# TensorE warm-up matmuls around the first attention groups, and a new order of score and value matmuls within a step

A Trainium2 kernel in raw Bass, reviewed for correctness before it was run.

## The reference

~~~python
import numpy as np
import jax
import jax.numpy as jnp
def _softmax(x, axis=-1):
    return jax.nn.softmax(x, axis=axis)
def _gelu(x):
    return jax.nn.gelu(x, approximate=True)
def _silu(x):
    return jax.nn.silu(x)
def _sigmoid(x):
    return jax.nn.sigmoid(x)
def _layernorm(x, axis=-1, eps=1e-05):
    m = jnp.mean(x, axis=axis, keepdims=True)
    v = jnp.var(x, axis=axis, keepdims=True)
    return (x - m) / jnp.sqrt(v + eps)
def _scatter_add(tgt, idx, src, axis=0):
    return tgt.at[idx].add(src)
def _segment_sum(src, seg, n):
    return jax.ops.segment_sum(src, seg, n)
kernel_name = 'mk_adaln_d1_jaxref_r8_61d2ea'
def setup_inputs(seed: int=0):
    np.random.seed(seed)
    _w = jnp.asarray
    def _L0_attn_setup():
        import jax, jax.numpy as jnp
        import numpy as np
        NUM_HEAD = 16
        D_Q = 64
        D_KV = 64
        ROPE_BASE = 10000.0
        def _cos_sin(seq_len, dim):
            pos = jnp.arange(seq_len, dtype=jnp.float32)[:, None]
            ids = jnp.arange(dim // 2, dtype=jnp.float32)
            theta = ROPE_BASE ** (-2.0 * ids) / (dim // 2)
            r = pos * theta[None, :]
            return (jnp.cos(r), jnp.sin(r))
        def _rope(x, cos, sin):
            b, s, d = x.shape
            xv = x.reshape(b, s, d // 2, 2)
            x0, x1 = (xv[..., 0], xv[..., 1])
            out = jnp.stack([x0 * cos - x1 * sin, x1 * cos + x0 * sin], axis=-1)
            return out.reshape(b, s, d)
        key = jax.random.key(seed)
        ks = jax.random.split(key, 10)
        d_model, d_q, d_kv = (128, D_Q, D_KV)
        b, s = (2, 256)
        w = lambda k, i, o: jax.random.normal(k, (i, o), dtype=jnp.float32) * 0.02
        return {'x': jax.random.normal(ks[0], (b, s, d_model), dtype=jnp.float32), 'Wd_q_w': w(ks[1], d_model, d_q), 'Wd_q_b': jnp.zeros((d_q,), jnp.float32), 'Wu_q_w': w(ks[2], d_q, d_model), 'Wu_q_b': jnp.zeros((d_model,), jnp.float32), 'Wq_r_w': w(ks[3], d_q, d_model), 'Wq_r_b': jnp.zeros((d_model,), jnp.float32), 'Wk_r_w': w(ks[4], d_model, d_model), 'Wk_r_b': jnp.zeros((d_model,), jnp.float32), 'Wd_kv_w': w(ks[5], d_model, d_kv), 'Wd_kv_b': jnp.zeros((d_kv,), jnp.float32), 'Wu_k_w': w(ks[6], d_kv, d_model), 'Wu_k_b': jnp.zeros((d_model,), jnp.float32), 'Wu_v_w': w(ks[7], d_kv, d_model), 'Wu_v_b': jnp.zeros((d_model,), jnp.float32), 'Wo_w': w(ks[8], d_model, d_model), 'Wo_b': jnp.zeros((d_model,), jnp.float32)}
    _L0_attn_in = _L0_attn_setup()
    def _L0_ffn_setup():
        import jax, jax.numpy as jnp
        import numpy as np
        B, L, H, E, FF, C = (4, 256, 128, 8, 512, 2)
        key = jax.random.key(seed)
        ks = jax.random.split(key, 6)
        s = 0.02
        return {'x': jax.random.normal(ks[0], (B, L, H), dtype=jnp.float32), 'Wg': jax.random.normal(ks[1], (H, E), dtype=jnp.float32) * s, 'W1': jax.random.normal(ks[2], (E, H, FF), dtype=jnp.float32) * s, 'b1': jnp.zeros((E, FF), dtype=jnp.float32), 'W2': jax.random.normal(ks[3], (E, FF, H), dtype=jnp.float32) * s, 'b2': jnp.zeros((E, H), dtype=jnp.float32)}
    _L0_ffn_in = _L0_ffn_setup()
    _L0_c = _w((lambda *s: np.random.randn(*s).astype(np.float32) * 0.05)(4, 128))
    _L0_wmod = _w((lambda *s: np.random.randn(*s).astype(np.float32) * 0.05)(128, 6 * 128) * 128 ** (-0.5))
    _d = {'L0_attn_x': _L0_attn_in['x'], 'L0_attn_Wd_q_w': _L0_attn_in['Wd_q_w'], 'L0_attn_Wd_q_b': _L0_attn_in['Wd_q_b'], 'L0_attn_Wu_q_w': _L0_attn_in['Wu_q_w'], 'L0_attn_Wu_q_b': _L0_attn_in['Wu_q_b'], 'L0_attn_Wq_r_w': _L0_attn_in['Wq_r_w'], 'L0_attn_Wq_r_b': _L0_attn_in['Wq_r_b'], 'L0_attn_Wk_r_w': _L0_attn_in['Wk_r_w'], 'L0_attn_Wk_r_b': _L0_attn_in['Wk_r_b'], 'L0_attn_Wd_kv_w': _L0_attn_in['Wd_kv_w'], 'L0_attn_Wd_kv_b': _L0_attn_in['Wd_kv_b'], 'L0_attn_Wu_k_w': _L0_attn_in['Wu_k_w'], 'L0_attn_Wu_k_b': _L0_attn_in['Wu_k_b'], 'L0_attn_Wu_v_w': _L0_attn_in['Wu_v_w'], 'L0_attn_Wu_v_b': _L0_attn_in['Wu_v_b'], 'L0_attn_Wo_w': _L0_attn_in['Wo_w'], 'L0_attn_Wo_b': _L0_attn_in['Wo_b'], 'L0_ffn_Wg': _L0_ffn_in['Wg'], 'L0_ffn_W1': _L0_ffn_in['W1'], 'L0_ffn_b1': _L0_ffn_in['b1'], 'L0_ffn_W2': _L0_ffn_in['W2'], 'L0_ffn_b2': _L0_ffn_in['b2'], 'L0_c': _L0_c, 'L0_wmod': _L0_wmod}
    _x0 = _d['L0_attn_x']
    _d['L0_attn_x'] = jax.random.normal(jax.random.fold_in(jax.random.key(seed), 1), (4, 512, 128), dtype=_x0.dtype)
    del _x0
    return _d
def reference(L0_attn_x, L0_attn_Wd_q_w, L0_attn_Wd_q_b, L0_attn_Wu_q_w, L0_attn_Wu_q_b, L0_attn_Wq_r_w, L0_attn_Wq_r_b, L0_attn_Wk_r_w, L0_attn_Wk_r_b, L0_attn_Wd_kv_w, L0_attn_Wd_kv_b, L0_attn_Wu_k_w, L0_attn_Wu_k_b, L0_attn_Wu_v_w, L0_attn_Wu_v_b, L0_attn_Wo_w, L0_attn_Wo_b, L0_ffn_Wg, L0_ffn_W1, L0_ffn_b1, L0_ffn_W2, L0_ffn_b2, L0_c, L0_wmod):
    def _L0_attn_ref(x, Wd_q_w, Wd_q_b, Wu_q_w, Wu_q_b, Wq_r_w, Wq_r_b, Wk_r_w, Wk_r_b, Wd_kv_w, Wd_kv_b, Wu_k_w, Wu_k_b, Wu_v_w, Wu_v_b, Wo_w, Wo_b):
        import jax, jax.numpy as jnp
        import numpy as np
        NUM_HEAD = 16
        D_Q = 64
        D_KV = 64
        ROPE_BASE = 10000.0
        def _cos_sin(seq_len, dim):
            pos = jnp.arange(seq_len, dtype=jnp.float32)[:, None]
            ids = jnp.arange(dim // 2, dtype=jnp.float32)
            theta = ROPE_BASE ** (-2.0 * ids) / (dim // 2)
            r = pos * theta[None, :]
            return (jnp.cos(r), jnp.sin(r))
        def _rope(x, cos, sin):
            b, s, d = x.shape
            xv = x.reshape(b, s, d // 2, 2)
            x0, x1 = (xv[..., 0], xv[..., 1])
            out = jnp.stack([x0 * cos - x1 * sin, x1 * cos + x0 * sin], axis=-1)
            return out.reshape(b, s, d)
        b, s, d_model = x.shape
        h = NUM_HEAD
        hd = d_model // h
        scale = jnp.sqrt(jnp.float32(h + D_KV + D_Q))
        def heads(t):
            return t.reshape(b, s, h, hd).transpose(0, 2, 1, 3)
        cos, sin = _cos_sin(s, d_model)
        ct_q = x @ Wd_q_w + Wd_q_b
        qt_c = heads(ct_q @ Wu_q_w + Wu_q_b)
        qt_r = heads(_rope(ct_q @ Wq_r_w + Wq_r_b, cos, sin))
        query = qt_c + qt_r
        ct_kv = x @ Wd_kv_w + Wd_kv_b
        kt_c = heads(ct_kv @ Wu_k_w + Wu_k_b)
        kt_r = heads(_rope(x @ Wk_r_w + Wk_r_b, cos, sin))
        key = kt_c + kt_r
        value = heads(ct_kv @ Wu_v_w + Wu_v_b)
        attn = jnp.einsum('bhqd,bhkd->bhqk', query, key) / scale
        attn = jax.nn.softmax(attn, axis=-1)
        out = jnp.einsum('bhqk,bhkd->bhqd', attn, value)
        out = out.transpose(0, 2, 1, 3).reshape(b, s, d_model)
        return out @ Wo_w + Wo_b
    def _L0_ffn_ref(x, Wg, W1, b1, W2, b2):
        import jax, jax.numpy as jnp
        import numpy as np
        B, L, H, E, FF, C = (4, 256, 128, 8, 512, 2)
        b, l, h = x.shape
        e = Wg.shape[1]
        n = b * l
        k = min(max(int(n * C / e), 1), n)
        xt = x.reshape(n, h)
        S = jax.nn.sigmoid(xt @ Wg).T
        G, I = jax.lax.top_k(S, k)
        ex = xt[I]
        hid = jax.nn.gelu(jnp.einsum('ekh,ehf->ekf', ex, W1) + b1[:, None, :], approximate=False)
        out = (jnp.einsum('ekf,efh->ekh', hid, W2) + b2[:, None, :]) * G[..., None]
        new_x = jnp.zeros_like(xt).at[I.reshape(-1)].add(out.reshape(-1, h))
        return new_x.reshape(b, l, h)
    x = L0_attn_x
    mod = (_silu(L0_c) @ L0_wmod).reshape(L0_c.shape[0], 6, 1, -1)
    sa, ca, ga, sb, cb, gb = (mod[:, 0], mod[:, 1], mod[:, 2], mod[:, 3], mod[:, 4], mod[:, 5])
    ga = (2 * (ga >= 0) - 1) * jnp.maximum(jnp.abs(ga), 0.25)
    gb = (2 * (gb >= 0) - 1) * jnp.maximum(jnp.abs(gb), 0.25)
    h = _layernorm(x, axis=-1) * (1 + ca) + sa
    x = x + ga * _L0_attn_ref(h, L0_attn_Wd_q_w, L0_attn_Wd_q_b, L0_attn_Wu_q_w, L0_attn_Wu_q_b, L0_attn_Wq_r_w, L0_attn_Wq_r_b, L0_attn_Wk_r_w, L0_attn_Wk_r_b, L0_attn_Wd_kv_w, L0_attn_Wd_kv_b, L0_attn_Wu_k_w, L0_attn_Wu_k_b, L0_attn_Wu_v_w, L0_attn_Wu_v_b, L0_attn_Wo_w, L0_attn_Wo_b)
    h = _layernorm(x, axis=-1) * (1 + cb) + sb
    x = x + gb * _L0_ffn_ref(h, L0_ffn_Wg, L0_ffn_W1, L0_ffn_b1, L0_ffn_W2, L0_ffn_b2)
    return x
_drawn_inputs = setup_inputs
def setup_inputs(seed=0):
    import zlib
    import numpy as np
    out = dict(_drawn_inputs(seed))
    spreads = {'L0_attn_Wd_q_b': (0.0, 0.8),
     'L0_attn_Wu_q_b': (0.0, 0.8),
     'L0_attn_Wq_r_b': (0.0, 0.8),
     'L0_attn_Wk_r_b': (0.0, 0.8),
     'L0_attn_Wd_kv_b': (0.0, 0.8),
     'L0_attn_Wu_k_b': (0.0, 0.8),
     'L0_attn_Wu_v_b': (0.0, 0.8),
     'L0_attn_Wo_b': (0.0, 0.314),
     'L0_ffn_b1': (0.0, 0.8),
     'L0_ffn_b2': (0.0, 0.404)}
    factors = {'L0_attn_Wd_q_w': 8.0,
     'L0_attn_Wu_q_w': 8.0,
     'L0_attn_Wq_r_w': 8.0,
     'L0_attn_Wk_r_w': 8.0,
     'L0_attn_Wd_kv_w': 8.0,
     'L0_attn_Wu_k_w': 8.0,
     'L0_attn_Wu_v_w': 8.0,
     'L0_attn_Wo_w': 8.0,
     'L0_ffn_Wg': 2.796,
     'L0_ffn_W1': 5.222,
     'L0_ffn_W2': 4.752}
    for name, (base, spread) in spreads.items():
        noise = np.random.default_rng([zlib.crc32(name.encode()), seed]).standard_normal(out[name].shape)
        drawn = base * np.exp(spread * noise) if base else spread * noise
        out[name] = jnp.asarray(drawn.astype(out[name].dtype))
    for name, factor in factors.items():
        out[name] = (out[name] * factor).astype(out[name].dtype)
    return out
~~~

## The kernel before

This version passed the check below.

Parts that the change does not touch are left out, as marked.

~~~python
import numpy as np
import concourse.bass as bass
from concourse import mybir
from contextlib import ExitStack
NB, L, D = 4, 512, 128
NT = NB * L
NH, HD = 16, 8
DC = 64
TC = L // 128
NS = NB * NH // 4
NE, FF, CAP = 8, 512, 2
TOP = NT * CAP // NE
FC = FF // 128
SC = TOP // 128
SCALE = 1.0 / 12.0
EPS = 1e-5
PART_Q = [0, 0, 0, 1, 1, 2]
PART_K = [1, 0, 2, 0, 1, 0]
PR = 8 * len(PART_Q)
HW = D + NE + D
ROUNDS = 15
EXACT = 10
EXP_BANKS = [(4, 5)[n] if n < 2 else (4, 5, 7)[(n + 1) % 3] for n in range(2 * 2 * TC)]
TURN_BANKS, LAST_TURN = (0, 2), 7
CHUNKS, SLOT_BANK = ((0, 2), (2, NE)), (2, 6)
M_GA, M_SB, M_CB, M_GB = range(4)
def build(nc, t, out):
    fp32, bf16, fp16, i32 = mybir.dt.float32, mybir.dt.bfloat16, mybir.dt.float16, mybir.dt.int32
    ACT = mybir.ActivationFunctionType
    ALU = mybir.AluOpType
    AX = mybir.AxisListType
    ds = bass.ds
    qs_dram = nc.dram_tensor("q_parts", [NB, len(PART_Q), 2, HD, 8, L], bf16, kind="Internal").ap()
    ks_dram = nc.dram_tensor("k_parts", [NB, len(PART_Q), 2, HD, 8, L], bf16, kind="Internal").ap()
    rows_dram = nc.dram_tensor("rows", [NT, HW], fp32, kind="Internal").ap()
    ctx = ExitStack()
    with ctx:
        def sb(name, shape, dt=fp32):
            return ctx.enter_context(nc.sbuf_tensor(name, shape, dt))
        def sem(name):
            return ctx.enter_context(nc.semaphore(name))
        X = sb("X", [128, NB * TC, D])
        cT = sb("cT", [D, NB])
        wmod = sb("wmod", [D, 6 * D])
        w_x = sb("w_x", [D, 3 * D])
        w_ct = sb("w_ct", [128, 5 * D])
# ... lines 47 to 53 left out
        wg_wide = sb("wg_wide", [D, 15 + 128])
        ident = sb("ident", [128, 128])
        se = sb("se", [D, 4, NB])
        modcol = sb("modcol", [D, 4, NB])
# ... lines 58 to 66 left out
        MQ, EK, MK, EQ = (sb(n, [128, 2, 2, L], bf16) for n in ("MQ", "EK", "MK", "EQ"))
# ... lines 68 to 71 left out
        PT = big[:, :].rearrange("p (u j c q) -> p u j c q", u=2, j=4, c=TC)
        VA = sb("VA", [128, 2, TC, 4, 32])
# ... lines 74 to 108 left out
        NSEG = 128 // NE
        NSEG_ACT = 13
# ... lines 111 to 131 left out
        ps = ctx.enter_context(nc.psum_tensor("ps", [128, 8, 512], fp32))
# ... lines 133 to 179 left out
        def _(sp):
            sp.dma_start(cT[:], t["cT"]).then_inc(l_c, 16)
            sp.dma_start(wmod[:], t["wmod"]).then_inc(l_c, 16)
            sp.dma_start(ident[:], t["ident"]).then_inc(l_id, 16)
            for b in range(NB):
                sp.dma_start(X[:, b * TC:(b + 1) * TC, :],
# ... lines 186 to 199 left out
            def store_parts(b, u):
                for buf, dram, order, done, w in ((kp, ks_dram, PART_K, s_kl, w_k),
# ... lines 202 to 204 left out
                    for p in range(3):
                        at = [j for j in range(len(order)) if order[j] == p]
                        step = at[1] - at[0] if len(at) > 1 else 1
                        sp.dma_start(
                            places[:, at[0]:at[-1] + 1:step, :],
                            buf[:, u, p, :].unsqueeze(1).to_broadcast([128, len(at), L])).then_inc(w[u], 16)
            def load_group(s, kbuf, qbuf, slot, done):
# ... lines 212 to 219 left out
            def load_max(s, slot):
                sp.wait_ge(s_parts, s + 1)
                for half in range(2):
                    for p in range(3):
                        r = 64 * half + PR + p
                        sp.dma_start(EQ[r:r + 1, slot].rearrange("p i q -> p (i q)"),
                                     mxp[8 * half:8 * half + 8, slot, p, :]).then_inc(l_e[slot], 16)
            def step(s, u, more_max=True, more=True):
                if more_max:
                    sp.wait_ge(s_mx, 8 * (s + 2))
# ... lines 230 to 248 left out
            for u in range(2):
                sp.wait_ge(w_k[u], 16 + 96)
                sp.wait_ge(w_q[u], 16 + 96)
            step(0, 0)
            step(1, 1)
            with sp.Fori(1, NS // 2 - 2) as it:
                step(it * 2, 0)
                step(it * 2 + 1, 1)
            step(12, 0)
            step(13, 1, more_max=False)
            step(14, 0, more_max=False)
            sp.wait_ge(s_gate, 2)
            for b in range(NB):
# ... lines 262 to 288 left out
        def _(pool):
# ... lines 290 to 309 left out
            def rotate_q(b):
                pool.wait_ge(s_qt, b + 2)
                nc.gpsimd.tensor_tensor(qad[:], qcs[:], qss[:], ALU.add).then_inc(s_qad, 1)
            def parts_q(b, u, more=True):
                pool.wait_ge(s_qad, b + 2)
                pool.wait_ge(s_u, b + 2)
# ... lines 316 to 327 left out
            parts_q(NB - 2, 0)
            parts_q(NB - 1, 1, more=False)
            pool.wait_ge(s_prep, 2)
            def values(s, u):
# ... lines 332 to 422 left out
        def _(act):
# ... lines 424 to 472 left out
            def gates_out(b):
                act.wait_ge(s_gl, b + 1)
                cols = slice(b * TC * NE, (b + 1) * TC * NE)
                nc.scalar.activation(ge[:, cols], ps[:, 1, cols], ACT.Exp, scale=-1.0).then_inc(s_ge, 1)
            def step(s, u, prev=True, more_max=True, last=False, banks=EXP_BANKS):
                for n in range(16):
                    if n == 0 and prev:
                        out_copy(s - 2)
                    if n == 2 and more_max:
# ... lines 482 to 489 left out
                    act.wait_ge(s_sc, 16 * s + n + 1)
                    nc.scalar.activation(PT[:, u, 2 * i + half, kc, :], ps[:, banks[n], :], ACT.Exp,
                                         scale=SCALE).then_inc(s_ex, 1)
            max_out(0)
            max_out(1)
            step(0, 0, prev=False, more_max=False)
            step(1, 1, prev=False)
            with act.Fori(1, NS // 2 - 1) as it:
                step(it * 2, 0)
                step(it * 2 + 1, 1)
            step(14, 0, banks=(4, 5) * 8)
            step(15, 1, more_max=False, last=True, banks=(4, 5) * 8)
            out_copy(15)
            gates_out(2)
# ... lines 504 to 535 left out
        def _(dve):
# ... lines 537 to 600 left out
            def rotate_k(b):
# ... lines 602 to 604 left out
                nc.vector.scalar_tensor_tensor(out=kss[:], in0=ps[:, 3, :], scalar=bcol[:, 6:7], in1=sin_t[:],
                                               op0=ALU.add, op1=ALU.mult).then_inc(s_kt, 1)
            def parts_k(b, u, more=True):
                dve.wait_ge(s_kt, b + 2)
                nc.vector.tensor_tensor(kad[:], kcs[:], kss[:], ALU.add).then_inc(s_kad, 1)
# ... lines 610 to 642 left out
            def maxima(s, u, n):
# ... lines 644 to 646 left out
                nc.vector.tensor_reduce(mx[:, u, :].rearrange("p (h a) -> p h a", h=2)[:, :, n],
                                        ps[:, max_bank(u, n):max_bank(u, n) + 2, :], AX.X, ALU.max,
                                        negate=True).then_inc(s_mxd, 1)
            def step(s, u, prev=True, more_max=True):
                for n in range(8):
                    if n == TC and prev:
                        normed(s - 2, TURN_BANKS[u])
                    if more_max:
# ... lines 655 to 703 left out
            parts_k(NB - 2, 0)
            parts_k(NB - 1, 1, more=False)
            for n in range(3, 8):
                maxima(0, 0, n)
            for n in range(8):
                maxima(1, 1, n)
            step(0, 0, prev=False)
            step(1, 1, prev=False)
            with dve.Fori(1, NS // 2 - 1) as it:
                step(it * 2, 0)
                step(it * 2 + 1, 1)
            dve.wait_ge(s_xb, 1)
            a_out(0)
# ... lines 717 to 826 left out
                    rest = a_n.rearrange("p (e s) a -> p e s a", s=NSEG)[:, :, NSEG_ACT:NSEG, :]
                    nc.vector.tensor_tensor(rest, rest, tok16[:, NSEG_ACT:NSEG].unsqueeze(1).unsqueeze(3).to_broadcast(
                        [128, last - first, NSEG - NSEG_ACT, 16]), ALU.mult)
                nc.vector.tensor_tensor(one_b[:, t16, :], posb_h[:, t16].unsqueeze(2).to_broadcast([128, width, 32]),
                                        iota32[:].unsqueeze(1).to_broadcast([128, width, 32]),
                                        ALU.is_equal).then_inc(s_one_ab, 1)
                if n == 1:
                    rows_up(0, 0)
                dve.wait_ge(s_slot, 3 * n + 3)
                for w in range(4):
                    nc.vector.tensor_copy(
                        idx[32 * w:32 * w + 32, first:last, :],
                        ps[0:32, SLOT_BANK[n] + 1, first * 16:last * 16].rearrange(
                            "p (e c w) -> p e c w", c=4, w=4)[:, :, :, w]).then_inc(s_idx, 1)
            def gated(e, u):
                b2v = b2r[:, e:e + 1, :] if isinstance(e, int) else b2r[:, ds(e, 1), :]
                for h in range(2):
                    tiles = slice(h * SC // 2, (h + 1) * SC // 2)
                    dve.wait_ge(s_dn, e * 2 + h + 1)
                    nc.vector.tensor_tensor(yb[:, u, tiles], ps[:, 5 + h, 0:TOP // 2].rearrange("p (c d) -> p c d", d=D),
                                            b2v.to_broadcast([128, SC // 2, D]), ALU.add).then_inc(s_yb, 1)
                    if h == 0:
                        dve.wait_ge(s_gg, e + 1)
                        if not (isinstance(e, int) and e < 2):
                            dve.wait_ge(w_sc[u], (e // 2) * 64)
                    dve.wait_ge(s_yb, e * 2 + h + 1)
                    nc.vector.tensor_tensor(ys[:, u, tiles], yb[:, u, tiles], gg[:, u, tiles],
                                            ALU.mult).then_inc(s_yo, 1)
            factors(0, 0)
            rows_up(1, 1)
            factors(1, 1)
            gated(0, 0)
            with dve.Fori(0, NE // 2 - 1) as it:
                for u in (1, 0):
                    e = it * 2 + 2 - u
                    rows_up(e + 1, 1 - u)
                    factors(e + 1, 1 - u)
                    gated(e, u)
            gated(NE - 1, 1)
        @block.tensor
        def _(pe):
            mm = nc.tensor.matmul
            pe.wait_ge(s_silu, 4)
            for j, m in enumerate((0, 1, 3, 4)):
                ins = mm(ps[:, 4, j * NB:(j + 1) * NB], wmod[:, m * D:(m + 1) * D], se[:, 3, :], start=True, stop=True)
            ins.then_inc(s_mod, 1)
            def modrows(b):
                if b >= 2:
                    pe.wait_ge(s_modr, b - 1)
                mm(ps[:, 2 + b % 2, :], se[:, 3, b:b + 1].to_broadcast([D, 128]), wmod[:, 2 * D:6 * D],
                   start=True, stop=True).then_inc(s_mod, 1)
            modrows(0)
            modrows(1)
            pe.wait_ge(l_id, 16)
            pe.wait_ge(s_modc, 2)
            for n in range(NB + 2):
                if n < NB:
                    b = n
                    pe.wait_ge(s_xn, b + 1)
                    if b >= 2:
                        pe.wait_ge(s_hT, b - 1)
                    for c in range(TC):
                        ins = nc.tensor.transpose(ps[:, 6 + b % 2, c * 128:(c + 1) * 128], xn[:, b * TC + c, :],
                                                  ident[:])
                    ins.then_inc(s_T, 1)
                if 1 <= n <= NB:
                    b = n - 1
                    pe.wait_ge(s_hT, b + 1)
                    if b == 0:
                        pe.wait_ge(l_w, 48)
                    if b >= 2:
                        pe.wait_ge(s_ct, b - 1)
                    mm(ps[:, b % 2, :], w_x[:, 0:D], hT[:, b, :], start=True, stop=True).then_inc(s_CT, 1)
                if n >= 2:
                    b = n - 2
                    pe.wait_ge(s_ct, b + 1)
                    if b >= 2:
                        pe.wait_ge(s_vd, b - 1)
                    for c in range(TC):
                        ins = mm(ps[:, 4 + b % 2, c * 128:(c + 1) * 128], ct[64:128, b, c * 128:(c + 1) * 128],
                                 w_ct[64:128, 4 * D:5 * D], start=True, stop=True)
                    ins.then_inc(s_V, 1)
                if 2 <= n < NB:
                    modrows(n)
            pe.wait_ge(s_modr, NB)
            with pe.Fori(0, NB) as b:
                h_b = hT[:, ds(b, 1), :].rearrange("p o t -> p (o t)")
                c_b = ct[:, ds(b, 1), :].rearrange("p o t -> p (o t)")
                pe.wait_ge(s_kt, b + 1)
                mm(ps[:, 2, :], w_x[:, D:2 * D], h_b, start=True, stop=True)
                mm(ps[:, 3, :], w_x[:, 2 * D:3 * D], h_b, start=True, stop=True).then_inc(s_kAB, 1)
                pe.wait_ge(s_vd, NB)
                pe.wait_ge(s_kf, b + 1)
                mm(ps[:, 5, :], w_ct[:, 3 * D:4 * D], c_b, start=True, stop=True).then_inc(s_kc, 1)
                pe.wait_ge(s_qt, b + 1)
                mm(ps[:, 6, :], w_ct[:, D:2 * D], c_b, start=True, stop=True)
                mm(ps[:, 7, :], w_ct[:, 2 * D:3 * D], c_b, start=True, stop=True).then_inc(s_qAB, 1)
                pe.wait_ge(s_u, b + 1)
                mm(ps[:, 4, :], w_ct[:, 0:D], c_b, start=True, stop=True).then_inc(s_qc, 1)
            def max_unit(s, u, n):
                i, qc = n // 4, n % 4
                if n == 0:
                    pe.wait_ge(l_m[u], (s // 2 + 1) * 64)
                if n == TC + 1:
                    if not (isinstance(s, int) and s < 4):
                        pe.wait_ge(s_no, s - 3)
                elif not (isinstance(s, int) and 8 * s + n < 2):
                    pe.wait_ge(s_mxd, 8 * s + n - (n != TC))
                for half in range(2):
                    rows = slice(64 * half, 64 * half + PR)
                    ins = mm(ps[:, max_bank(u, n) + half, :], MQ[rows, u, i, qc * 128:(qc + 1) * 128],
                             MK[rows, u, i, :], start=True, stop=True)
                ins.then_inc(s_mx, 1)
            def max_turn(s, u):
                pe.wait_ge(s_mxd, 8 * s + 8)
                if not (isinstance(s, int) and s == 0):
                    pe.wait_ge(s_mn, s)
                nc.tensor.transpose(ps[0:16, 7, 0:128], mx[:, u, :], ident[:]).then_inc(s_mt, 1)
            def exp_unit(s, u, n, banks=EXP_BANKS):
                i, kc, half = n // 8, (n // 2) % 4, n % 2
                if n == 0:
                    pe.wait_ge(l_e[u], (s // 2 + 1) * 160)
                if banks is EXP_BANKS and n == 4:
                    pe.wait_ge(s_mn, s + 2)
                elif banks is EXP_BANKS and n > 4:
                    pe.wait_ge(s_ex, 16 * s + n - 2)
                elif not (isinstance(s, int) and 16 * s + n < 2):
                    pe.wait_ge(s_ex, 16 * s + n - 1)
                rows = slice(64 * half, 64 * half + PR + 3)
                mm(ps[:, banks[n], :], EK[rows, u, i, kc * 128:(kc + 1) * 128], EQ[rows, u, i, :],
                   start=True, stop=True).then_inc(s_sc, 1)
            def weigh(s, u, kc, cols=slice(0, L)):
                if cols.start:
                    pass
                else:
                    pe.wait_ge(s_ex, 16 * s + 2 * kc + 10)
                if kc == 0 and not cols.start:
                    pe.wait_ge(s_va, s + 1)
                    if not (isinstance(s, int) and s == 0):
                        pe.wait_ge(s_oe, s)
                for j in range(4):
                    ins = mm(ps[32 * j:32 * j + 32, 6, cols], VA[:, u, kc, j, :], PT[:, u, j, kc, cols],
                             start=kc == 0 and not cols.start, stop=kc == TC - 1 and cols.stop == L)
                if kc == TC - 1 and cols.stop == L:
                    ins.then_inc(s_pv, 1)
            def out_turn(s, bank):
                pe.wait_ge(s_oe, s + 1)
                if bank == LAST_TURN:
                    pe.wait_ge(s_mn, NS)
                    pe.wait_ge(s_no, s)
                else:
                    pe.wait_ge(s_mxd, 8 * s + 8 * 4 + TC - 1)
                for c in range(TC):
                    ins = nc.tensor.transpose(ps[:, bank, c * 128:(c + 1) * 128], osb[:, c * 128:(c + 1) * 128], ident[:])
                ins.then_inc(s_ot, 1)
            def turn_a(b):
                pe.wait_ge(s_no, 4 * b + 4)
                if b >= 1:
                    pe.wait_ge(s_aTe, b)
                for c in range(TC):
                    ins = nc.tensor.transpose(ps[:, 0, c * 128:(c + 1) * 128],
                                              An[:, b, c].rearrange("p g d -> p (g d)"), ident[:])
                ins.then_inc(s_aT, 1)
            def project(b):
                pe.wait_ge(s_aTe, b + 1)
                if b >= 1:
                    pe.wait_ge(s_x2, b)
                if b == NB - 1:
                    pe.wait_ge(s_ge, b)
                for c in range(TC):
                    ins = mm(ps[:, 1, c * 128:(c + 1) * 128], aT[:, b % 2, c * 128:(c + 1) * 128],
                             wo_g[:, b, :], start=True, stop=True)
                ins.then_inc(s_y, 1)
            def turn_h(b):
                pe.wait_ge(s_xn2, b + 1)
                if b >= 1:
                    pe.wait_ge(s_h2e, b)
                for c in range(TC):
                    ins = nc.tensor.transpose(ps[:, 2, c * 128:(c + 1) * 128], xn2[:, b % 2, c, :], ident[:])
                ins.then_inc(s_h2t, 1)
            def route_top(b):
                pe.wait_ge(s_h2e, b + 1)
                for c in range(TC):
                    n = b * TC + c
                    ins = mm(ps[:, 3, 0:128], wg_wide[:, 15 - n:143 - n], h2T[:, b % 2, c * 128:(c + 1) * 128],
                             start=n == 0, stop=n == NB * TC - 1)
                if b == NB - 1:
                    ins.then_inc(s_lg, 1)
            def route_gates(b):
                pe.wait_ge(s_x2, max(b, NB - 2) + 1)
                if b >= 1:
                    pe.wait_ge(s_ge, b)
                for c in range(TC):
                    n = b * TC + c
                    ins = mm(ps[:, 1, n * NE:(n + 1) * NE], h2T[:, b % 2, c * 128:(c + 1) * 128], wg[:],
                             start=True, stop=True)
                ins.then_inc(s_gl, 1)
            def keep_warm(n):
                for _ in range(n):
                    mm(ps[:, 4, :], ident[:], wmod[:, 0:512], start=True, stop=True)
            def beside_14(n):
                for at, stage, b in ((0, turn_a, 0), (1, project, 0), (2, turn_a, 1), (4, project, 1),
                                     (5, turn_a, 2), (7, project, 2)):
                    if n == at:
                        stage(b)
            def step(s, u, prev=True, prev2=True, more_max=True, turn=True, beside=None, banks=EXP_BANKS):
                for n in range(8):
                    if n == 1 and turn:
                        max_turn(s + 1, 1 - u)
                    if n == 4 and prev2:
                        out_turn(s - 2, TURN_BANKS[u] if more_max else LAST_TURN)
                    if more_max:
                        max_unit(s + 2, u, n)
                    exp_unit(s, u, 2 * n, banks)
                    exp_unit(s, u, 2 * n + 1, banks)
                    if prev:
                        weigh(s - 1, 1 - u, n // 2, slice(n % 2 * (L // 2), (n % 2 + 1) * (L // 2)))
                    if beside is not None:
                        beside(n)
            pe.wait_ge(s_kt, NB + 1)
            for n in range(8):
                max_unit(0, 0, n)
            for done in (s_kf, s_u, s_qt):
                pe.wait_ge(done, NB + 1)
            max_turn(0, 0)
            for n in range(8):
                max_unit(1, 1, n)
            max_turn(1, 1)
            step(0, 0, prev=False, prev2=False, turn=False)
            step(1, 1, prev2=False)
            with pe.Fori(1, NS // 2 - 1) as it:
                step(it * 2, 0)
                step(it * 2 + 1, 1)
            pe.wait_ge(s_mxd, 8 * NS)
            pe.wait_ge(s_gate, 2)
            pe.wait_ge(s_prep, 4)
            step(14, 0, more_max=False, beside=beside_14, banks=(4, 5) * 8)
            for n in range(8):
                if n == 4:
                    out_turn(13, LAST_TURN)
                exp_unit(15, 1, 2 * n, (4, 5) * 8)
                exp_unit(15, 1, 2 * n + 1, (4, 5) * 8)
                if n < TC:
                    weigh(14, 0, n)
                elif n > TC:
                    weigh(15, 1, n - TC - 1)
                if n in (0, 3, 7):
                    turn_h(n // 3)
                elif n in (2, 5):
                    route_top(n // 3)
                    route_gates(n // 3)
                elif n == 6:
                    out_turn(14, LAST_TURN)
            weigh(15, 1, TC - 1)
            route_top(2)
            out_turn(15, LAST_TURN)
            route_gates(2)
            turn_a(3)
            project(3)
            keep_warm(1)
            turn_h(3)
            route_top(3)
            route_gates(3)
            pe.wait_ge(l_top, 16 * 8)
            with pe.Fori(0, ROUNDS // 5) as it:
                for v in range(5):
                    pe.wait_ge(s_cnt, it * 5 + v + 1)
                    mm(ps[:, 0, 0:3], same_e[:], cnt3, start=True, stop=True).then_inc(s_tot, 1)
            pe.wait_ge(s_sel, 1)
            mm(ps[:, 0, 0:1], same_e[:], cnt_gt, start=True, stop=True)
            mm(ps[:, 0, 1:2], lower[:], ep[:, 127:128], start=True, stop=True).then_inc(s_selp, 1)
            pe.wait_ge(s_sel, 2)
            mm(ps[:, 0, 2:3], lower[:], pp[:, 127:128], start=True, stop=True).then_inc(s_selp, 1)
            pe.wait_ge(s_sel, 3)
            pe.wait_ge(s_ge, NB)
            nc.tensor.transpose(ps[:, 1, 0:128], junk, ident[:]).then_inc(s_selp, 1)
            def turn(e, u):
                pe.wait_ge(g_in[u], (e // 2 + 1) * 64)
                if not (isinstance(e, int) and e == 0):
                    pe.wait_ge(s_gx, e)
                for c in range(SC):
                    ins = nc.tensor.transpose(ps[:, 0, c * 128:(c + 1) * 128], ex[:, u, c, 0:D], ident[:])
                ins.then_inc(s_gt, 1)
            def up(e, u, chunks):
                if 0 in chunks:
                    pe.wait_ge(s_gx, e + 1)
                    pe.wait_ge(l_w1[u], (e // 2 + 1) * 16)
                for f in chunks:
                    if not (isinstance(e, int) and e == 0):
                        pe.wait_ge(s_gelu, (e - 1) * FC + f + 1)
                    mm(ps[:, 1 + f, :], w1s[:, u, f * 128:(f + 1) * 128], exT[:, u, :],
                       start=True, stop=True).then_inc(s_up, 1)
            TURN_AT = 5
            for n, (first, last) in enumerate(CHUNKS):
                if n == 1:
                    keep_warm(4)
                pe.wait_ge(s_one_ab, n + 1)
                if n == 1:
                    pe.wait_ge(s_one_t, 1)
                for e in range(first, last):
                    if n == 1 and e == TURN_AT:
                        turn(0, 0)
                    for s in range(NSEG):
                        ins = mm(ps[0:16, SLOT_BANK[n], 32 * e:32 * e + 32], one_a[:, e * NSEG + s, :],
                                 one_b[:, e * NSEG + s, :], start=s == 0, stop=s == NSEG - 1)
                ins.then_inc(s_slot, 1)
                pe.wait_ge(s_slot, 3 * n + 2)
                for e in range(first, last):
                    ins = nc.tensor.transpose(ps[0:32, SLOT_BANK[n] + 1, 16 * e:16 * e + 16],
                                              slots[0:16, 32 * e:32 * e + 32], ident[0:16, 0:16])
                ins.then_inc(s_slot, 1)
            def down(e, u):
                pe.wait_ge(s_gelu, e * FC + FC)
                pe.wait_ge(l_w2[u], (e // 2 + 1) * 16)
                for c in range(SC):
                    h, at = c // (SC // 2), c % (SC // 2)
                    if at == 0 and not (isinstance(e, int) and e == 0):
                        pe.wait_ge(s_yb, e * 2 + h - 1)
                    for f in range(FC):
                        ins = mm(ps[:, 5 + h, at * 128:(at + 1) * 128], hid[:, u, f, c * 128:(c + 1) * 128],
                                 w2s[:, u, f, :], start=f == 0, stop=f == FC - 1)
                    if at == SC // 2 - 1:
                        ins.then_inc(s_dn, 1)
            def expert(e, u):
                up(e, u, range(1, FC - 1))
                turn(e + 1, 1 - u)
                up(e, u, range(FC - 1, FC))
                up(e + 1, 1 - u, range(1))
                down(e, u)
            up(0, 0, range(FC))
            turn(1, 1)
            up(1, 1, range(1))
            pe.wait_ge(s_idx, 8)
            down(0, 0)
            with pe.Fori(0, NE // 2 - 1) as it:
                expert(it * 2 + 1, 1)
                expert(it * 2 + 2, 0)
            up(NE - 1, 1, range(1, FC))
            down(NE - 1, 1)
def tables():
    ids = np.arange(D // 2, dtype=np.float32)
    theta = (np.float32(10000.0) ** (np.float32(-2.0) * ids) / np.float32(D // 2)).astype(np.float32)
    r = np.arange(L, dtype=np.float32)[None, :] * theta[:, None]
    cos, sin = np.repeat(np.cos(r), 2, 0), np.repeat(np.sin(r), 2, 0)
    sin[0::2] *= -1.0
    return cos.astype(np.float32), sin.astype(np.float32)
def kernel(**inputs):
    import concourse.bacc as bacc
    from concourse.bass_utils import run_bass_kernel_spmd as run
    a = {k.replace("L0_attn_", "").replace("L0_ffn_", "").replace("L0_", ""): np.asarray(v) for k, v in inputs.items()}
    order = np.array([(8 * half + h8) * HD + d for half in range(2) for d in range(HD) for h8 in range(8)])
    swapped = order ^ 1
    vorder = np.array([(8 * half + 2 * g + i) * HD + d
                       for g in range(4) for i in range(2) for half in range(2) for d in range(HD)])
    none = np.zeros((DC, D), np.float32)
    cos, sin = tables()
    part = np.arange(128)
    seg = part // (128 // NE)
    arrays = {
        "x": a["x"],
        "cT": a["c"].T,
        "wmod": a["wmod"],
        "w_x": np.concatenate([a["Wd_q_w"], a["Wd_kv_w"], a["Wk_r_w"][:, order], a["Wk_r_w"][:, swapped]], 1),
        "w_ct": np.concatenate([
            np.concatenate([a["Wu_q_w"][:, order], a["Wq_r_w"][:, order], a["Wq_r_w"][:, swapped], none, none], 1),
            np.concatenate([none, none, none, a["Wu_k_w"][:, order], a["Wu_v_w"][:, vorder]], 1)], 0),
        "bcol": np.stack([np.concatenate([a["Wd_q_b"], a["Wd_kv_b"]]), a["Wu_q_b"][order], a["Wq_r_b"][order],
                          a["Wq_r_b"][swapped], a["Wu_k_b"][order], a["Wk_r_b"][order], a["Wk_r_b"][swapped]], 1),
        "brow": np.stack([a["Wu_v_b"][vorder], a["Wo_b"]]),
        "cos": cos[order], "sin": sin[order],
        "wo": a["Wo_w"][vorder, :],
        "wg": a["Wg"],
        "ident": np.eye(128, dtype=np.float32),
        "w1": a["W1"], "w2": a["W2"], "b2": a["b2"],
        "b1c": a["b1"].reshape(NE, FC, 128).transpose(2, 0, 1),
        "same_e": (seg[:, None] == seg[None, :]).astype(np.float16),
        "lower": ((seg[:, None] == seg[None, :]) & (part[:, None] < part[None, :])).astype(np.float32),
        "scale_t": np.tile(2.0 ** (2 * np.arange(ROUNDS - 1, -1, -1)), (128, 1)).astype(np.float32),
        "cand_t": np.tile(np.append(np.array([1, 2, 3, 0]) * 4 ** np.arange(ROUNDS - 1, -1, -1)[:, None], [[0] * 4], 0),
                          (128, 1, 1)).astype(np.int32),
        "iota32": np.tile(np.arange(32), (128, 1)).astype(np.float16),
        "tok16": (np.arange(128 // NE)[None, :] * 128 + part[:, None]).astype(np.float16),
    }
    arrays = {k: np.ascontiguousarray(v) for k, v in arrays.items()}
    nc = bacc.Bacc("TRN2", target_bir_lowering=False, num_devices=1)
    t = {k: nc.dram_tensor("in_" + k, list(v.shape), mybir.dt.from_np(v.dtype), kind="ExternalInput").ap()
         for k, v in arrays.items()}
    out = nc.dram_tensor("out", [NB, L, D], mybir.dt.float32, kind="ExternalOutput").ap()
    build(nc, t, out)
    r = run(nc, [{"in_" + k: v for k, v in arrays.items()}], core_ids=[0])
    return r.results[0]["out"]
~~~

## The change

The change keeps the PE array's clock up while the attention pipeline fills. It adds short bf16 matmuls, made from bit views of `ident` and `wmod`, between the first max units and in step 0, and their results go to PSUM bank 6, which the value matmuls overwrite later. In the steady step it also puts the half-width `weigh` matmuls between the two score matmuls of each turn, so that PE has work while ACT drains the previous score bank.

~~~diff
--- before.py
+++ after.py
@@ -1023,8 +1023,13 @@
                 ins.then_inc(s_gl, 1)
             def keep_warm(n):
                 for _ in range(n):
                     mm(ps[:, 4, :], ident[:], wmod[:, 0:512], start=True, stop=True)
+            warm_w = ident[:].bitcast(bf16)[:, 0:128]
+            warm_x = wmod[:].bitcast(bf16)[:, 0:512]
+            def stay_warm(n):
+                for _ in range(n):
+                    mm(ps[:, 6, :], warm_w, warm_x, start=True, stop=True)
             def beside_14(n):
                 for at, stage, b in ((0, turn_a, 0), (1, project, 0), (2, turn_a, 1), (4, project, 1),
                                      (5, turn_a, 2), (7, project, 2)):
                     if n == at:
@@ -1037,23 +1042,25 @@
                         out_turn(s - 2, TURN_BANKS[u] if more_max else LAST_TURN)
                     if more_max:
                         max_unit(s + 2, u, n)
                     exp_unit(s, u, 2 * n, banks)
-                    exp_unit(s, u, 2 * n + 1, banks)
                     if prev:
                         weigh(s - 1, 1 - u, n // 2, slice(n % 2 * (L // 2), (n % 2 + 1) * (L // 2)))
+                    exp_unit(s, u, 2 * n + 1, banks)
                     if beside is not None:
                         beside(n)
             pe.wait_ge(s_kt, NB + 1)
             for n in range(8):
                 max_unit(0, 0, n)
+                stay_warm(2)
             for done in (s_kf, s_u, s_qt):
                 pe.wait_ge(done, NB + 1)
             max_turn(0, 0)
             for n in range(8):
                 max_unit(1, 1, n)
+                stay_warm(3)
             max_turn(1, 1)
-            step(0, 0, prev=False, prev2=False, turn=False)
+            step(0, 0, prev=False, prev2=False, turn=False, beside=lambda n: stay_warm(2))
             step(1, 1, prev2=False)
             with pe.Fori(1, NS // 2 - 1) as it:
                 step(it * 2, 0)
                 step(it * 2 + 1, 1)
~~~

## The check

The check is the build for the chip, then a run in the instruction-level simulator with its race detector on. The run must end, and the outputs must be finite and agree with the reference within bounds. The ways it can end:

A. it passes
B. a data race: two accesses to the same memory (SBUF, PSUM or DRAM) that nothing orders, a PSUM bank conflict among them
C. a semaphore race: a wait that different increments can meet, or an increment or clear that is not ordered with a wait and can change what the wait sees
D. deadlock or hang: instructions wait on each other for ever, whether the build finds the cycle, the simulator stops, or the run times out
E. NaN or inf turns up in an output or on the way
F. wrong values: finite, but they differ from the reference by more than the check allows
G. a read of memory that was never written or still holds another tile's data, or an access out of bounds
H. the build refuses the kernel: no space, an operand or instruction that the hardware rules do not allow, or a check of the builder such as low-precision accumulation
I. the chip stops the program with an error

## The review, before the run

**Bank 6 in the prologue (least trusted).** The last projection trip issues `mm(ps[:, 6, :], w_ct[:, D:2 * D], c_b, ...)` for batch 3. That bank is then read to form the rotated query. PE learns that the read is over from `s_qt` reaching `NB + 1` = 5. Inside the loop, trip 3 waited only for `s_qt >= 4`, which covers batch 2.

After the loop PE waits for `s_kt >= 5`, which frees banks 2 and 3, and starts `max_unit(0, 0, n)`. The wait `for done in (s_kf, s_u, s_qt)` stands after all eight of those units. That was enough before, because the waits on `s_mxd` and `s_no` fit max units that stay in banks 0 to 3.

Now `stay_warm(2)` follows unit 0 and writes all of `ps[:, 6, :]` before that wait. Unit 0 waits only for `l_m[0] >= 64`, and unit 1 has no `s_mxd` wait because 8*0+1 < 2. Unit 2 asks for one maximum and unit 3 for two. Four warm matmuls can therefore run with no news from DVE beyond `s_kt`.

`l_m[0]` could still order the read if SP loaded group 0 after storing batch 3. That part of SP is not shown. DVE, however, resumes with `for n in range(3, 8): maxima(0, 0, n)` after `parts_k(NB - 1, ...)`, so maxima 0 to 2 very likely sit inside the last `parts_k`. Group 0 would then have to be loaded before batch 3's parts are all stored. It needs only batch 0's data.

On that reading nothing orders the batch-3 query read before the first warm write. The Trainium skill's PSUM page says a PE write and another engine's read in one bank and quadrant collide.

**Values of the warm matmuls.** `wmod[:].bitcast(bf16)[:, 0:512]` covers 256 fp32 columns, and the even bf16 columns are the low mantissa halves. These are close to random bits, so about 1 in 256 has an all-ones exponent. That is roughly 128 NaN or inf values among 32768. Zero weights times those give NaN, so bank 6 receives NaN.

These values should not reach the output if the batch-3 query was already read. `weigh` at `kc == 0`, columns 0:256, has `start=True` and clears the written bits of the whole bank in each quadrant. Columns 256:512 then overwrite. A simulator that checks every result for finiteness would still object.

**Other warm sites.** The calls beside `max_unit(1, 1, n)` follow the `s_qt` wait. Step 0 has `prev=False`, so no `weigh` group is open in bank 6 and `out_copy` has nothing to read yet. PE order puts `weigh(0, ...)` after them. Both are safe.

**Operands.** PE already read `wmod` in `modrows` and waited for `l_id`. The bf16 views are 128x128 and 128x512, and the output is one full bank. The size-changing `bitcast` is the only build risk.

**Reordered `weigh`.**
- For group s-1 it waits `s_ex >= 16*(s-1) + 2*kc + 10`, at most 16*s. All those exps were fed in the previous step, so no wait points forward.
- `s_oe` at `kc == 0` needs `out_copy(s-2)`, which ACT runs before exp 0 of step s. This is safe.
- The second half has no wait but follows the first half in PE order.
- `PT` reuse: exp 0 of the next step still follows every `weigh` of this one, so `s_sc` orders the overwrite.

**Banks 4, 5 and 7.** Exp unit n > 4 waits `16*s + n - 2`, which frees the bank used at n-3. `max_turn` at n == 1 still follows exp 1, whose wait of 16*s covers the last bank-7 exp of the previous step. This is safe.

**Semaphore counts.** `stay_warm` increments nothing, and the reordering moves increments without adding any. `s_sc` stays at 16 per step, and `s_pv` at 1 per group.

**Chances:** A 24%, B 41%, C 1%, D 2%, E 22%, F 4%, G 1%, H 4%, I 1%.

Forecast: B

## The result

The version produced NaN or inf.

~~~text
NonfiniteError: wmod has 112 nan elements, 0.1708984375%
~~~

## The repair

A later version passed the same check. Against the failing version:

~~~diff
--- before.py
+++ after.py
@@ -1018,23 +1018,22 @@
                     pe.wait_ge(s_ge, b)
                 for c in range(TC):
                     n = b * TC + c
                     ins = mm(ps[:, 1, n * NE:(n + 1) * NE], h2T[:, b % 2, c * 128:(c + 1) * 128], wg[:],
                              start=True, stop=True)
                 ins.then_inc(s_gl, 1)
             def keep_warm(n):
                 for _ in range(n):
                     mm(ps[:, 4, :], ident[:], wmod[:, 0:512], start=True, stop=True)
-            warm_w = ident[:].bitcast(bf16)[:, 0:128]
-            warm_x = wmod[:].bitcast(bf16)[:, 0:512]
+            warm_x = ones[:].bitcast(bf16)
             def stay_warm(n):
                 for _ in range(n):
-                    mm(ps[:, 6, :], warm_w, warm_x, start=True, stop=True)
+                    mm(ps[:, 6, 0:256], warm_x[:, 0:128], warm_x, start=True, stop=True)
             def beside_14(n):
                 for at, stage, b in ((0, turn_a, 0), (1, project, 0), (2, turn_a, 1), (4, project, 1),
                                      (5, turn_a, 2), (7, project, 2)):
                     if n == at:
                         stage(b)
             def step(s, u, prev=True, prev2=True, more_max=True, turn=True, beside=None, banks=EXP_BANKS):
                 for n in range(8):
                     if n == 1 and turn:
                         max_turn(s + 1, 1 - u)
@@ -1045,27 +1044,27 @@
                     exp_unit(s, u, 2 * n, banks)
                     if prev:
                         weigh(s - 1, 1 - u, n // 2, slice(n % 2 * (L // 2), (n % 2 + 1) * (L // 2)))
                     exp_unit(s, u, 2 * n + 1, banks)
                     if beside is not None:
                         beside(n)
             pe.wait_ge(s_kt, NB + 1)
             for n in range(8):
                 max_unit(0, 0, n)
-                stay_warm(2)
             for done in (s_kf, s_u, s_qt):
                 pe.wait_ge(done, NB + 1)
             max_turn(0, 0)
+            pe.wait_ge(s_ones, 1)
             for n in range(8):
                 max_unit(1, 1, n)
-                stay_warm(3)
+                stay_warm(4)
             max_turn(1, 1)
-            step(0, 0, prev=False, prev2=False, turn=False, beside=lambda n: stay_warm(2))
+            step(0, 0, prev=False, prev2=False, turn=False, beside=lambda n: stay_warm(4))
             step(1, 1, prev2=False)
             with pe.Fori(1, NS // 2 - 1) as it:
                 step(it * 2, 0)
                 step(it * 2 + 1, 1)
             pe.wait_ge(s_mxd, 8 * NS)
             pe.wait_ge(s_gate, 2)
             pe.wait_ge(s_prep, 4)
             step(14, 0, more_max=False, beside=beside_14, banks=(4, 5) * 8)
             for n in range(8):
~~~

## Which parts matter

Each of these was run through the same check:

- only the part of the repair at lines 1027 to 1031 (from `warm_w = ident[:].bitcast(bf16)[:, 0:128]`) of the failing version: failed with a data race ("PsumBankConflict: PSUM bank conflict (core 0): PE WRITE(ps) and the earlier DVE READ(ps) both use PSUM bank 6, partitions 0-31, and nothing orders them: the earlier instruction is DVE instruction #104 and engine PE is only synchronized with DVE instructions through #100. Two engines may not access one 2048-byte PSUM bank within the same 32-partition quadrant at the same time, reads included and whether or not their bytes overlap (here partitions 0-127 on DVE and 0-127 on PE): the bank is one single-ported RAM per partition and the hardware does not arbit")
- only the part of the repair at lines 1054 to 1054 (from `stay_warm(2)`) of the failing version: produced NaN or inf, as before
- only the part of the repair at lines 1058 to 1062 (from `for n in range(8):`) of the failing version: produced NaN or inf, as before
- the repair without its part at lines 1027 to 1031 (from `warm_w = ident[:].bitcast(bf16)[:, 0:128]`) of the failing version: produced NaN or inf, as before
- the repair without its part at lines 1054 to 1054 (from `stay_warm(2)`) of the failing version: failed with a data race ("PsumBankConflict: PSUM bank conflict (core 0): PE WRITE(ps) and the earlier DVE READ(ps) both use PSUM bank 6, partitions 0-31, and nothing orders them: the earlier instruction is DVE instruction #104 and engine PE is only synchronized with DVE instructions through #100. Two engines may not access one 2048-byte PSUM bank within the same 32-partition quadrant at the same time, reads included and whether or not their bytes overlap (here partitions 0-127 on DVE and 0-127 on PE): the bank is one single-ported RAM per partition and the hardware does not arbit")
- the repair without its part at lines 1058 to 1062 (from `for n in range(8):`) of the failing version: passed the check

## Why

**The fault.** The warm matmul takes its moving operand from `warm_x = wmod[:].bitcast(bf16)[:, 0:512]`. The tensor is `wmod = sb("wmod", [D, 6 * D])`, 128 by 768 in fp32, loaded with finite values. A bit view as bf16 cuts each word in two. The high half is a coarse copy of the number. The low half is 16 mantissa bits, read as if it held a sign, an exponent and a mantissa of its own.

The view covers 128 x 512 = 65536 bf16 elements, and half of them, 32768, are low halves. A bf16 is NaN or inf when its eight exponent bits are all ones. For near-random bits that is 1 in 256, about 128 elements, nearly all NaN. The tool counted 112, and 112 / 65536 is exactly the printed 0.1708984375%. The message therefore counts this slice of the operand and does not describe a result in PSUM.

The old `keep_warm` reads `wmod[:, 0:512]` as fp32 and sees only finite numbers. The other operand, `ident[:].bitcast(bf16)[:, 0:128]`, is clean: 1.0 splits into 0x3F80 and 0x0000, and 0.0 into two zeros.

**A second fault stood behind it.** `stay_warm(2)` after `max_unit(0, 0, n)` writes `ps[:, 6, :]` before `for done in (s_kf, s_u, s_qt)`. The projection loop left query results in bank 6. With only lines 1027 to 1031 changed (operand and output width), the run failed with a PSUM bank conflict between that kind of PE write and a DVE read of bank 6. PE was synchronized with DVE only through #100, and the read was #104.

**What the runs decide.**
- Lines 1027 to 1031 are needed. Without them the rest of the repair still produced NaN or inf. They take both operands from `ones[:].bitcast(bf16)`. If that tensor holds 1.0 in fp32, as its name says, each word splits into 1.0 and 0.0. This removes the non-finite operand and does not merely hide it.
- Line 1054 is needed too. Without its removal the conflict came up. Deleting those calls leaves every warm matmul behind the `s_qt` wait, so this is also a cure. Alone it still gave NaN, because the warm calls beside `max_unit(1, 1, n)` and in step 0 read the same operand.
- Lines 1058 to 1062 have no part in it. The repair without them passed. They hold `pe.wait_ge(s_ones, 1)` and the counts raised to 4. The check found no race on `ones` without that wait, so something else orders its writing; the printed code does not show what.
- Narrowing the output to `ps[:, 6, 0:256]` did not lift the conflict, which came up with the narrowed output in place.
- The reordered `weigh` stays in the passing version and is cleared.

Of the combinations run, the smallest that passes is lines 1027 to 1031 (new operand and narrowed output) together with the removal of `stay_warm(2)` at line 1054.

**Not settled.** The evidence does not show which warm matmul raised the NaN error, nor whether the conflict would have come at that same instruction. The statement behind DVE #104 is not printed; the batch-3 query read fits. Whether the NaN values would have reached the output was not run.

## On a chip

The NaN operand alone would probably do no harm: once the query has been read, nothing shown reads bank 6 before `weigh` writes it with `start=True`, and the Trainium skill's page on PSUM says such a matmul overwrites and clears the bank's written bits, so the second half at `kc == 0` overwrites too. The unordered warm writes behind it could do harm, since the same page says a TensorE write that meets a VectorE read in one bank and quadrant raises a collision error and spoils the read. None of this was run on a chip.

## The review in hindsight

The review named the cause and chose another letter. It worked out "roughly 128 NaN or inf values among 32768" for the low mantissa halves, against 112 found, and then gave E 22% and B 41%.

What went wrong is the weight given to "These values should not reach the output if the batch-3 query was already read." The sentence itself fits the code, but the review weighed the fault by its effect on the result, although case E also counts NaN or inf on the way. It then wrote "A simulator that checks every result for finiteness would still object." The message shows the operand itself was judged, at `wmod`.

The two suspicions were not equally firm. Non-finite elements in that slice follow from arithmetic on printed lines, and every warm call reads them whatever the timing. The race rested in part on lines the review marked as "not shown". Both faults begin at the same `stay_warm(2)` calls, so the order of reporting was the real question, and the review did not ask it.

Its race finding was right: the run with only lines 1027 to 1031 changed failed with a bank 6 conflict that fits the one it described. It was also right to clear the bank 6 ordering of the other warm sites and the reordered `weigh`, though those sites read the same NaN operand. The bitcast, which it left as a small build risk, did build.

## What to carry to other kernels

When a tensor is viewed through a narrower float type, work out the low half of each word: finite fp32 data with near-random low mantissa bits gives about one non-finite bf16 in 256 low halves, while words such as 1.0 and 0.0 split cleanly. Filler matmuls need finite operands even when their result is thrown away, because the check objected to the operand it read. A filler write to a PSUM bank is also a real access, so find the last reader of that bank and the wait that covers it. When two faults meet at one call, removing one may only uncover the other.
